# A change to a kernel

A Trainium2 kernel in raw Bass. Each change is traced through the code before it is run; then its result is given, and at the end why.

## The inputs

From the reference program:

~~~python
kernel_name = 'mk_flamingo_gated_d2_seqx_r2_f53e9f'
~~~

The reference program's inputs, by name, type and shape:

~~~text
x: float32 [8, 512, 512]
ctx_1024: float32 [8, 120, 512]
mask_BxS2_ik0: int32 [8, 120]
g_xattn: float32 [2]
g_ffn: float32 [2]
L0_xattn_W_q: float32 [512, 512]
L0_xattn_W_k: float32 [512, 512]
L0_xattn_W_v: float32 [512, 512]
L0_xattn_W_o: float32 [512, 512]
L0_ffn_Wc: float32 [512, 32, 4]
L0_ffn_bc: float32 [32, 4]
L0_ffn_W1: float32 [32, 4, 512, 32]
L0_ffn_b1: float32 [32, 4, 32]
L0_ffn_W2: float32 [32, 4, 512, 32]
L0_ffn_b2: float32 [32, 4, 512]
L1_xattn_Wq: float32 [512, 512]
L1_xattn_bq: float32 [512]
L1_xattn_Wk: float32 [512, 512]
L1_xattn_bk: float32 [512]
L1_xattn_Wv: float32 [512, 512]
L1_xattn_bv: float32 [512]
L1_xattn_Wo: float32 [512, 512]
L1_xattn_bo: float32 [512]
L1_ffn_W_r: float32 [512, 512]
L1_ffn_W_k: float32 [512, 512]
L1_ffn_W_v: float32 [512, 512]
L1_ffn_mu_r: float32 [512]
L1_ffn_mu_k: float32 [512]
~~~

## The kernel

This version passes the check below. Parts that the changes do not touch are left out, as marked.

~~~python
from collections import namedtuple
from contextlib import ExitStack
import concourse.bass as bass
import numpy as np
from concourse import mybir
ALU = mybir.AluOpType
ACT = mybir.ActivationFunctionType
AX = mybir.AxisListType
F32 = mybir.dt.float32
F32R = mybir.dt.float32r
I32 = mybir.dt.int32
P = 128
B, T, D = 8, 512, 512
S2 = 120
H, DK = 16, 32
C = D // P
NT = T // P
HJ = P // DK
# ... lines 19 to 68 left out
class Place:
    def __init__(self, nc, start, end):
        self.nc, self.here, self.end, self.at = nc, start, end, {}
    def __call__(self, name, shape, dt=F32):
        at = -(-self.here // 32) * 32
        self.here = at + 4 * int(np.prod(shape[1:]))
        assert self.here <= self.end, (name, self.here - self.end)
        self.at[name] = at
        return self.nc.alloc_sbuf_tensor_at(name, shape, dt, offset=at)
    def over(self, name, shape, other, dt=F32):
        return self.nc.alloc_sbuf_tensor_at(name, shape, dt, offset=self.at[other])
# ... lines 80 to 102 left out
def three_passes(pe, out, lhs, rhs, ready=None, begun=False):
    for c in range(C):
        if ready is not None:
            ready(c)
        (ah, al), (bh, bl) = lhs(c), rhs(c)
# ... lines 108 to 111 left out
def keys_and_values(nc, sb, sem, bank, ctx_t, weights, biases, mask, mask_t, x, kh_d, kl_d, v_d, norms_d, following):
    N = B * S2
# ... lines 114 to 117 left out
    wh, wl = [a for a, _ in w_hl], [a for _, a in w_hl]
# ... lines 119 to 123 left out
    vo = sb("kv_vo", [S2, NV, D + 1])
    bk, bv, bv_hl, low_row = sb("kv_bk", [P, C]), sb("kv_bv", [2, D]), sb("kv_bv_hl", [P, D], F32R), sb("kv_low_row", [2, 1])
    one, ones = sb("kv_one", [P, S2]), sb("kv_ones", [P, S2], F32R)
    warm = sb("kv_warm", [P, D], F32R)
    mcol_i, vm = sb("kv_mcol_i", [S2, B], I32), sb("kv_vm", [S2, B])
# ... lines 129 to 132 left out
    full = [sem(f"kv_full{i}") for i in range(NB)]
# ... lines 134 to 152 left out
    def sync(sp):
# ... lines 154 to 166 left out
        def store_v(lay, u):
            n = 8 * lay + u
            sp.wait_ge(v_done, n + 1)
            sp.dma_start(v_d[lay][u * S2:(u + 1) * S2, :], vo[:, n % NV, :]).then_inc(v_st[n % NV], 16)
# ... lines 171 to 241 left out
    def scalar(act):
# ... lines 243 to 253 left out
        for n, (lay, kind, u) in enumerate(units):
# ... lines 255 to 259 left out
            if kind == "v" and lay:
# ... lines 261 to 264 left out
                act.activation(vo[:, k, 0:D], own_bank(n)[0:S2, :], ACT.Copy, scale=vm[:, u:u + 1]).then_inc(v_done, 1)
            else:
                act.wait_ge(full[n % NB], n // NB + 1)
                if kind == "v":
# ... lines 269 to 271 left out
                    act.activation(vo[:, k, 0:D], own_bank(n)[0:S2, :], ACT.Copy).then_inc(v_done, 1)
# ... lines 273 to 285 left out
    def vector(dve):
# ... lines 287 to 291 left out
        def mask_tables():
# ... lines 293 to 295 left out
            steps.link(dve.tensor_reduce(share[:, :], held[:, :].rearrange("p (b s) -> p b s", s=S2), AX.X, ALU.add))
# ... lines 297 to 301 left out
            steps.link(dve.tensor_tensor(vm[:, :], vm[:, :], empty[0:S2, :], ALU.max))
# ... lines 303 to 327 left out
        for n, (lay, kind, u) in enumerate(units):
# ... lines 329 to 356 left out
            if n in MEANS:
                for c in MEANS[n]:
                    ins = dve.tensor_reduce(mean[:, c], craw[:, c].rearrange("p (b s) -> p b s", s=S2), AX.X, ALU.add)
# ... lines 360 to 363 left out
            if n in FILLS:
                c = FILLS[n]
                by_batch = lambda a: a.rearrange("p (b s) -> p b s", s=S2)
                if c:
                    dve.wait_ge(filled, c)
                steps.link(dve.tensor_tensor(by_batch(fill[:, :]), by_batch(dropped[:, :]),
                                             mean[:, c].unsqueeze(2).broadcast_to([P, B, S2]), ALU.mult))
# ... lines 371 to 384 left out
    def tensor(pe):
        pe.wait_ge(warmed, 1)
        for _ in range(WARM):
            pe.matmul(bank[7][:, :], warm[:, 0:P], warm[:, :], start=True, stop=True)
        for n, (lay, kind, u) in enumerate(units):
# ... lines 390 to 410 left out
            else:
                cols = slice(u * S2, (u + 1) * S2)
                if lay:
                    pe.wait_ge(bv_done, 1)
                    pe.matmul(own_bank(n)[0:S2, :], ones[:, :], bv_hl[:, :], start=True, stop=False)
                last = three_passes(pe, own_bank(n)[0:S2, :],
# ... lines 417 to 422 left out
    def banks_read(pe, left):
        pe.wait_ge(k_lo, 16 - left)
    return Engines(sync, gpsimd, scalar, vector, tensor), banks_read
class Tiles:
    def __init__(self, nc, before, rooms):
        self.nc, self.rooms, self.places = nc, rooms, {}
        self.before = {name: at for place in before for name, at in place.at.items()}
    @property
    def at(self):
        return {name: at for place in self.places.values() for name, at in place.at.items()}
# ... lines 433 to 439 left out
    def over(self, name, shape, other, dt=F32):
        return self.nc.alloc_sbuf_tensor_at(name, shape, dt, offset=self.at[other])
class Uses:
    def __init__(self, before, turn, last, after=(), first=None):
        self.before, self.turn, self.last, self.after = before, turn, last, after
        self.first = turn if first is None else first
    def n(self, i, kind, k):
        known = i is None or isinstance(i, int)
        names = {None: self.before, 0: self.first, B - 1: self.last, B: self.after}.get(i, self.turn) \
            if known else self.turn
        at = [x for x, name in enumerate(names) if name == kind][k]
        if i is None:
            return at
        at += len(self.before)
        if known and i == 0:
            return at
        if known and i == B:
            return at + len(self.first) + len(self.turn) * (B - 2) + len(self.last)
        return i * len(self.turn) + (at + len(self.first) - len(self.turn))
# ... lines 459 to 477 stand in the diff
    TW = (("t", TB), ("w", W))
    MT = (("m", M), ("t", TB))
    FOUR = (*TW, ("v", V), ("m", M))
    n_ = lambda s: f"a{lay}_{s}"
    shapes = dict(
        wqh=([P, C, D], F32R), wql=([P, C, D], F32R), woh=([P, C, D], F32R), wol=([P, C, D], F32R),
        kl=([P, C, S2], F32R), mpick=([P, C, S2], F32R), kbd=([P, C, HJ * S2], F32R), vals=([S2, D + 1], F32),
        pick=([S2, H, DK], F32), bc=([P, C, P], F32R), mx=([P, NT, HJ, DK], F32), ident=([P, P], F32),
        mhalf=([P, NT], F32), gate=([P, 2], F32), part=([P, 1], F32), stats=([P, NT, 6], F32), mv=([P, NT, 2], F32),
        mark=([P, NT + 1], F32), ve=([P, NT], F32), rstd=([P, NT], F32), qh=([P, C, T], F32R), ql=([P, C, T], F32R),
        xth=([P, C, T], F32R), xtl=([P, C, T], F32R), pr=([S2, RING, T], F32), ath=([P, C, T], F32R),
        atl=([P, C, T], F32R), pvs=([P, C, T], F32), mt=([P, T], F32R), rs=([P, TQ], F32), rx=([P, TQ], F32R),
        xn=([P, NT, D], F32), x=([P, XS, NT, D] if route else [P, XS, X_SPAN // 4], F32), xr=([P, C, T], F32), mr=([P, 2 * T], F32), wch=([P, C, ES], F32R),
        wcl=([P, C, ES], F32R), bcol=([P, 1], F32), tie=([P, G], F32), lg=([P, T], F32), gmax=([P, GB], F32),
        perm=([P, T], F32), chosen=([P, NT, ES], F32), bq=([P, C], F32), bo=([P, D], F32), b2h=([ES, D], F32R), b2s=([ES, D], F32),
        b2l=([ES, D], F32R), rp=([ES, NT, GT, D], F32), permb=([ES, T], F32R), sums=([S2, H, DK], F32),
# ... lines 494 to 500 left out
    if route:
        allot(early, "wqh wql kl mpick kbd vals pick bc mx xr wch wcl bcol tie nstats nmv nmark nve nn mt " + small)
        allot(late, "qh ql xth xtl woh wol ath pvs atl rs rx lg gmax perm chosen pr xn x")
        allot(turned_place, "mr")
    else:
        allot(early, "wqh wql xth xtl rp xn permb b2h b2l bo x qh ql pvs woh wol pr ath atl kbd kl mpick vals pick bc b2s mx "
                     "mt rs rx sums bq " + small)
    wqh, wql, woh, wol, kl, mpick, kbd, v, pick, bc, mx, ident, mhalf, gate, part, stats, mv, mark, ve, rstd, qh, ql, \
        xth, xtl, pr, ath, atl, pvs, mt, rs, rx, xn, xs = (tile[n] for n in (
            "wqh wql woh wol kl mpick kbd vals pick bc mx ident mhalf gate part stats mv mark ve rstd qh ql xth xtl pr ath "
# ... lines 511 to 524 left out
    blank = xr[:, 0, :] if route else late.over(n_("blank"), [P, C * P], n_("bc"))[:, :]
    picks = blank[:, 0:C * S2].rearrange("p (c s) -> p c s", c=C)
    xn_0 = None if route else late.over(n_("xn_0"), [P, NT, D], n_("ql"))
    names = ("s0", "s1", "s2", "s3", "v", "w", "t", "m")
    bank = dict(zip(names, eight))
    full, free = {k: sem(n_("full_" + k)) for k in names}, {k: sem(n_("free_" + k)) for k in names}
# ... lines 531 to 540 left out
    normed, step = sem(n_("normed")), sem(n_("step"))
# ... lines 542 to 552 left out
    last_turn = lambda i: isinstance(i, int) and i == B - 1
    first_turn = lambda i: isinstance(i, int) and i == 0
    next_to_last = lambda i: isinstance(i, int) and i == B - 2
    prior = lambda i: None if first_turn(i) else i - 1
# ... lines 557 to 567 left out
    def load_x(sp, j, sem_=x_in):
# ... lines 569 to 572 left out
    def load_keys(sp, j):
        cols = bass.ds(j * S2, S2)
        src = io["kh"].rearrange("(c j p) s -> j p c s", p=DK, j=HJ)
        for a in range(HJ):
            sp.dma_start(f(kbd[a * DK:(a + 1) * DK, :, a * S2:(a + 1) * S2]), src[a][:, :, cols])\
              .then_inc(kbd_in, 16)
        sp.dma_start(f(kl[:, :, :]), rows(io["kl"])[:, :, cols]).then_inc(k_in, 16)
    def load_v(sp, j):
        sp.dma_start(v[:, :], io["v"][bass.ds(j * S2, S2), :]).then_inc(v_in, 16)
# ... lines 582 to 595 left out
    def load_weights(sp):
# ... lines 597 to 599 left out
        sp.dma_start(bcol[:, :], io["bc"].rearrange("(p a) -> p a", a=1)).then_inc(c_in, 16)
# ... lines 601 to 611 left out
    def spread_rows(pool, steps, q):
        rows_of = blank.rearrange("p (g j i) -> p g j i", g=C, j=HJ)
        for d in range(2):
            steps.link(pool.affine_select(out=rows_of, in_=rows_of, compare_op=ALU.not_equal, fill=1.0,
                                          base=-DK * q - d, pattern=[[-2 * HJ, C], [-2, HJ], [0, DK]],
# ... lines 617 to 623 left out
    def constants(pool, n):
# ... lines 625 to 639 left out
        if n == 8:
            steps.link(pool.tensor_copy(bc[:, :, :], blank.rearrange("p (g n) -> p g n", g=C)))
            steps.link(pool.memset(picks, 0.0))
            for j in range(HJ):
                steps.link(pool.affine_select(out=picks, in_=picks, compare_op=ALU.not_equal, fill=1.0,
                                              base=-DK * j, pattern=[[-1, C], [0, S2]], channel_multiplier=1))
# ... lines 646 to 650 left out
    def spread_tables(pool):
        steps = Steps(pool, fchain, CONST_STEPS[0][1] - 1)
        steps.link(pool.memset(picks, 0.0))
        for j in range(HJ):
            steps.link(pool.affine_select(out=picks, in_=picks, compare_op=ALU.not_equal, fill=1.0, base=-DK * j,
                                          pattern=[[-1, C], [0, S2]], channel_multiplier=1))
# ... lines 657 to 660 left out
        steps.link(pool.tensor_copy(bc[:, :, :], blank.rearrange("p (g n) -> p g n", g=C)))
# ... lines 662 to 684 left out
            eng.tensor_tensor(lo[:, c], raw[:, c], f(hi[:, c]), ALU.subtract).then_inc(w_lo[i], 1)
    def first_norm(pool, j, cs):
        by_token = mr[:, :].rearrange("q (p a t) -> q a t p", a=2, t=NT)
        mean, rstd_ = by_token[:, 0], by_token[:, 1]
        of = lambda c: xr[:, c].rearrange("q (t p) -> q t p", p=P)
        for c in cs:
            pool.wait_ge(xr_in, 32 * (j + 1))
            pool.tensor_tensor(of(c), of(c), mean, ALU.subtract).then_inc(centred, 1)
        for c in cs:
            pool.wait_ge(centred, C * j + c + 1)
            pool.tensor_tensor(of(c), of(c), rstd_, ALU.mult).then_inc(scaled, 1)
    def first_norm_high(act, j, cs=range(C)):
        for c in cs:
            act.wait_ge(scaled, C * j + c + 1)
            act.activation(xth[:, c], xr[:, c], ACT.Copy).then_inc(xt_hi, 1)
    def first_norm_low(dve, j, cs=range(C)):
# ... lines 701 to 714 stand in the diff
            sp.wait_ge(front.cleared, 1)
            load_x(sp, 0)
        if u == 7:
            load_perm(sp, 0)
            sp.dma_start(b2[:, :], io["b2"]).then_inc(w_in[2], 16)
            load_gates(sp)
            sp.dma_start(bq[:, :], io["bq"]).then_inc(c_in, 16)
        if u == HALF_U:
            front.half_written(sp)
            for t in range(NT):
                load_experts(sp, 0, t)
            load_query_weight(sp)
        if u == HALF_U + 2:
            sp.wait_ge(const, 2)
            load_keys(sp, 0)
            sp.dma_start(bo[:, :], io["bo"].partition_broadcast(P)).then_inc(bo_in, 16)
# ... lines 731 to 741 left out
    def sync(sp):
# ... lines 743 to 757 left out
            sp.wait_ge(free["t"], TB.n(i, "chosen", 0) + 1)
            sp.dma_start(io["chosen"][:, bass.ds((i - 1) * NT, NT)], chosen[:, :, :]).then_inc(chosen_st, 16)
        def turn(i):
            last, tail = last_turn(i), route and not first_turn(i)
            ahead = not last and not (isinstance(i, int) and i == B - 2)
            if route and last:
                for k, uses in WV:
                    sp.wait_ge(full[k], uses.n(B - 2, "q", 1) + 1)
                sp.wait_ge(xn_st, 16 * (B - 2))
                sp.wait_ge(chosen_st, 16 * (B - 2))
                sp.wait_ge(x_st, 16 * (B - 3))
                after[0].load_ahead(sp, 0)
            if merge and next_to_last(i):
                sp.wait_ge(full["t"], TB.n(i, "merge", 0) + 1)
                after[0].load_x(sp, 0)
            if merge and last:
                sp.wait_ge(x_st, 16 * (B - 2))
# ... lines 775 to 781 stand in the diff
                store_normed(i)
            if route and ahead:
                sp.wait_ge(xt_lo, C * (i + 2))
                if tail:
                    sp.sem_inc(step, 1)
                    sp.wait_ge(norm_st, 16 * i)
                    sp.sem_inc(step, 1)
                load_turned(sp, i + 2)
            if merge and ahead:
                for k, uses in TW:
                    sp.wait_ge(full[k], uses.n(i, "merge", 1) + 1)
                load_perm(sp, i + 2)
                for t in range(NT):
# ... lines 795 to 801 stand in the diff
                    sp.wait_ge(x_st, 16 * i)
                    sp.sem_inc(step, 1)
                    sp.wait_ge(x_in, 16 * i)
                    sp.sem_inc(step, 1)
                load_x(sp, i + XS - 1)
            if merge and ahead:
                if not first_turn(i):
                    sp.wait_ge(x_st, 16 * i)
                    sp.sem_inc(step, 1)
                sp.wait_ge(x_in, 16 * (i + 2))
                sp.sem_inc(step, 1)
                load_x(sp, i + 2)
            if not last:
                sp.wait_ge(full["v"], V.n(i, "pv", 3) + 1)
                load_v(sp, i + 1)
            if merge and next_to_last(i):
                for k, uses in WV:
# ... lines 819 to 821 left out
            if route and ahead_by(i, 3):
                sp.wait_ge(nrstd_done, i + 1)
                sp.sem_inc(step, 1)
                sp.dma_start(io["norms"][i + 3], nn[:, :, :]).then_inc(norm_st, 16)
            if tail:
                store_perm(i)
                if last:
                    sp.wait_ge(xn_st, 16 * (B - 1))
                    after[0].load_ahead(sp, 1)
                else:
                    store_chosen(i)
            for k, uses in WV:
                sp.wait_ge(free[k], uses.n(i, "o", 1) + 1)
                sp.sem_inc(step, 1)
            sp.dma_start(tokens(io["x_out"][i]), xs[:, place_of(i)]).then_inc(x_st, 16)
        sp.wait_ge(const, 4)
        turns(sp, turn, XS - 1 if route else 2, 2)
        if route:
# ... lines 840 to 846 stand in the diff
        sp.wait_ge(x_st, 16 * B)
    def gpsimd(pool):
        if merge:
            constants(pool, 0)
        else:
            low_parts(pool, 1)
        def power(count):
            pool.wait_ge(ve_done, count + 1)
            pool.tensor_tensor(rstd[:, :], ve[:, :], mhalf[:, :], ALU.pow).then_inc(rstd_done, 1)
        def add_bias(j):
            pool.wait_ge(normed, NT * (j + 1))
            for t in range(NT):
                pool.tensor_tensor(xs[:, place_of(j), t], xs[:, place_of(j), t], bo[:, :], ALU.add)\
                    .then_inc(bo_added, 1)
        def add_experts_bias(j, ts):
            if isinstance(j, int) and j == 2 and 0 in ts:
                pool.wait_ge(b2_in, 16)
# ... lines 864 to 867 left out
        def weigh_sums(i):
            pool.wait_ge(v_in, 16 * (i + 1))
            pool.tensor_tensor(sums[:, :, :].rearrange("s h r -> s (h r)"), pick[:, :, :].rearrange("s h r -> s (h r)"),
                               v[:, D:D + 1].broadcast_to([S2, H * DK]), ALU.mult).then_inc(sums_done, 1)
# ... lines 872 to 878 left out
        def turn(i):
            last = last_turn(i)
            if route and not first_turn(i):
# ... lines 882 to 897 left out
            if merge and first_turn(i):
# ... lines 899 to 917 left out
    def scalar(act, step_of=None):
        def turned_high(i, cs):
            for c in cs:
                k, use = turned(i, c)
                act.wait_ge(full[k], use + 1)
                act.activation(xth[:, c], bank[k][:, :], ACT.Copy).then_inc(xt_hi, 1)
        def second_norm(i, cs):
            for c in cs:
                k, uses = TW[c % 2]
                act.wait_ge(full[k], uses.n(i, "ln2", c // 2) + 1)
# ... lines 928 to 944 left out
        def begin(act, n):
            if n == 45:
                act.wait_ge(c_in, 16 * 4)
                act.activation(gate[:, :], gate[:, :], ACT.Tanh).then_inc(gated, 1)
            if n in QUERIES_AFTER:
                queries(None, QUERIES_AFTER[n])
            if n == EARLY_NORM:
                first_norm_high(act, 1)
            if n == BEGUN:
                negated_max(None)
            if n == SCORED:
                for h in range(HJ):
                    k = f"s{h}"
                    act.wait_ge(full[k], S.n(None, "score", -1) + 1)
                    act.activation(pr[:, h % RING, :], bank[k][0:S2, :], ACT.Exp, scale=SCALE).then_inc(free[k], 1)
        if route and step_of is not None:
            return begin(act, step_of)
# ... lines 962 to 969 stand in the diff
                   .then_inc(free[k], 1)
            def values(g):
                act.wait_ge(full["v"], V.n(i, "pv", g) + 1)
                act.activation(pvs[:, g], bank["v"][:, :], ACT.Copy).then_inc(free["v"], 1)
            for h in range(HJ if route and first_turn(i) else 0, 8):
                exp(h)
            values(0)
            if merge and last:
                after[0].transposed(act, None, (0, 1))
            for h in range(8, 12):
                exp(h)
            values(1)
            if tail:
                second_norm(i, (0, 1))
            if merge and last:
                after[0].transposed(act, None, (2, 3))
# ... lines 986 to 990 left out
            if tail:
                second_norm(i, (2, 3))
            if first_turn(i):
                output_weights_high(act)
            if merge and not last:
                turned_high(i, range(C))
            if merge and last:
                after[0].mixes_high(act, 0, 0, (2, 3))
            values(3)
            if merge and last:
                after[0].high_parts(act, 0)
            if not last:
                queries(i, (0,))
            if merge and first_turn(i):
                for of in (2, 3):
                    front.written(act, of)
# ... lines 1007 to 1013 stand in the diff
            if not last:
                queries(i, (2,))
            if route and last:
                after[0].evict_act(act, 0, 1, range(4))
            if tail:
                choices_out(i)
            if not last:
                queries(i, (3,))
                if route and ahead_by(i, 2):
                    first_norm_high(act, i + 2)
                negated_max(i)
            if merge and last:
                after[0].tanh_gate(act)
                after[0].high_parts(act, 1)
                after[0].mixes_high(act, 0, 1)
        def behind(act, p):
# ... lines 1030 to 1057 left out
    def vector(dve, step_of=None):
# ... lines 1059 to 1071 left out
        def later_statistics(i):
            steps = Steps(dve, nchain, NCHAIN * i)
            if first_turn(i):
# ... lines 1075 to 1081 left out
        def later_variance(i):
# ... lines 1083 to 1087 left out
            if not first_turn(i):
# ... lines 1089 to 1110 left out
        def turned_low(i, j, cs):
            for c in cs:
                k, _ = turned(i, c)
# ... lines 1114 to 1132 left out
        def maxima(i, r, ts=range(NT)):
            for t in ts:
                k, use = max_bank(i, r, t)
                dve.wait_ge(full[k], use + 1)
                dve.tensor_reduce(mx[:, t, :, r], bank[k][:, 0:HJ * S2].rearrange("p (a s) -> p a s", a=HJ),
# ... lines 1138 to 1200 left out
        def turn(i):
            last, tail = last_turn(i), route and not first_turn(i)
            steps = Steps(dve, dchain, BEFORE if first_turn(i) else BEFORE + FIRST + TURN * (i - 1))
# ... lines 1204 to 1215 left out
            elif not last:
# ... lines 1217 to 1219 left out
                if first_turn(i):
# ... lines 1221 to 1226 left out
            else:
                dve.wait_ge(x_st, 16 * (B - 2))
                after[0].mixes_first(dve, 0)
            dve.wait_ge(full["m"], M.n(i, "sum", 0) + 1)
            steps.link(dve.reciprocal(rs[:, :], bank["m"][:, 0:TQ]))
            steps.link(dve.tensor_copy(rx[:, :], rs[:, :]))
            dve.scalar_tensor_tensor(out=rx[:, :], in0=f(rx[:, :]), scalar=part[:, 0:1], in1=rs[:, :],
                                     op0=ALU.mult, op1=ALU.add).then_inc(free["m"], 1)
            if route and ahead_by(i, 3):
                later_variance(i)
            if merge and next_to_last(i):
                after[0].variance_first(dve)
            if tail and not last:
                choose(steps, i)
            if not last:
                queries(j, (0,))
# ... lines 1243 to 1249 stand in the diff
                choose(steps, i)
            if not last:
                queries(j, (1, 2))
                maxima(i, 0)
                maxima(i, 1, (0, 1))
                queries(j, (3,))
                maxima(i, 1, (2, 3))
                maxima(i, 2)
            for t in range(NT):
                k, uses = WV[t % 2]
                if merge and next_to_last(i) and t == NT - 1:
                    dve.wait_ge(bo_added, NT * B)
                    after[0].norm_first(dve)
                dve.wait_ge(full[k], uses.n(i, "o", t // 2) + 1)
                if t == 0:
                    if merge:
                        dve.wait_ge(x_in, 16 * (i + 1))
                        dve.wait_ge(bo_added, NT * (i + 1))
                if route and first_turn(i) and t == 0:
# ... lines 1269 to 1293 left out
    def tensor(pe, banks_read=None, step_of=None):
        def first_norm(i, cs):
            pe.wait_ge(normed, NT * (1 if i is None else i + 2))
            for c in cs:
                k, use = turned(i, c)
                pe.wait_ge(free[k], use)
# ... lines 1300 to 1304 left out
        def second_norm(i, cs):
            pe.wait_ge(normed, NT * i)
            for c in cs:
                k, uses = TW[c % 2]
                pe.wait_ge(free[k], uses.n(i, "ln2", c // 2))
# ... lines 1310 to 1313 left out
        def first_ready(i):
            def ready(c):
                if route:
                    pe.wait_ge(xt_lo, C * (0 if i is None else i + 1) + c + 1)
                else:
                    k, use = turned(i, c)
                    pe.wait_ge(free[k], use + 1)
            return ready
        def second_ready(i):
            return lambda c: pe.wait_ge(free[TW[c % 2][0]], TW[c % 2][1].n(i, "ln2", c // 2) + 1)
# ... lines 1324 to 1327 left out
            three_passes(pe, bank[k][:, :], lambda c: (wqh[:, c, cols], wql[:, c, cols]),
                         lambda c: (xth[:, c, :], xtl[:, c, :]),
                         first_ready(i) if m == 0 else None).then_inc(full[k], 1)
        def max_tile(i, j, r, t):
            k, use = max_bank(i, r, t)
            pe.wait_ge(free[k], use)
            if t == 0:
                pe.wait_ge(q_hi, C * j + r + 1)
            pe.matmul(bank[k][:, 0:HJ * S2], qh[:, r, t * P:(t + 1) * P], kbd[:, r, :], start=True, stop=True)\
              .then_inc(full[k], 1)
        def max_rows(i):
            for t in range(NT):
                k, use = max_bank(i, C - 1, t)
                pe.wait_ge(free[k], use + 1)
            pe.wait_ge(free["t"], TB.n(i, "mt", 0))
            for t in range(NT):
                last = pe.transpose(bank["t"][:, t * P:(t + 1) * P], mx[:, t].rearrange("p a m -> p (a m)"),
# ... lines 1345 to 1366 stand in the diff
                pe.wait_ge(permb_in, 16 * (j + 1))
            pe.wait_ge(free[k], uses.n(i, "merge", t // 2))
            out, cols = bank[k], slice(t * P, (t + 1) * P)
            biased = i is not None and not first_turn(i)
            if biased:
                pe.wait_ge(rp_biased, GT * (NT * (i - 1) + t + 1))
            else:
                pe.matmul(out[:, :], permb[:, cols], b2h[:, :], start=True, stop=False, skip_group_check=True)
                pe.matmul(out[:, :], permb[:, cols], b2l[:, :], start=False, stop=False, skip_group_check=True)
                pe.wait_ge(rp_in[t], 16 * GT * (j + 1))
            for a in range(GT):
                col = t * P + a * G
                last = pe.matmul(out[a * G:(a + 1) * G, :], f(permb[:, col:col + G]), rp[:, t, a, :],
                                 start=biased, stop=True, skip_group_check=True)
            last.then_inc(full[k], 1)
        def behind(pe, p):
            if p == 20:
# ... lines 1384 to 1391 left out
            if p in MAXIMA_AT:
                r, ts = MAXIMA_AT[p]
                if p == min(MAXIMA_AT):
                    pe.wait_ge(kbd_in, 16 * HJ)
# ... lines 1396 to 1408 left out
        def begin(pe, n):
            if n == min(QUERIES_AFTER):
                pe.wait_ge(w_lo[0], C)
            if n in MAXIMA_AFTER:
                if n == min(MAXIMA_AFTER):
                    pe.wait_ge(kbd_in, 16 * HJ)
# ... lines 1415 to 1426 left out
        if step_of is not None:
            return begin(pe, step_of) if route else behind(pe, step_of)
        if route:
            banks_read(pe, 1)
        def logits(i):
            pe.wait_ge(free["t"], TB.n(i, "logits", 0))
            three_passes(pe, bank["t"][:, :], lambda c: (wch[:, c, :], wcl[:, c, :]),
                         lambda c: (ath[:, c, :], atl[:, c, :]), second_ready(i)).then_inc(full["t"], 1)
        def choices(i):
            pe.wait_ge(permed, i)
            pe.wait_ge(free["t"], TB.n(i, "chosen", 0))
            for t in range(NT):
                last = pe.transpose(bank["t"][:, t * ES:(t + 1) * ES], perm[:, t * P:(t + 1) * P], ident[:, :])
            last.then_inc(full["t"], 1)
        def turn(i):
            last_, tail = last_turn(i), route and not first_turn(i)
# ... lines 1443 to 1449 stand in the diff
                    if merge:
                        pe.wait_ge(sums_done, i + 1)
                for h in range(HJ * g, HJ * (g + 1)):
                    for q in range(C):
                        ins = pe.matmul(bank["m"][q * DK:(q + 1) * DK, 0:TQ], sums[:, h, :],
                                        pr[:, h % RING, q * TQ:(q + 1) * TQ], start=(h == 0), stop=(h == H - 1),
                                        skip_group_check=True)
                if g == C - 1:
                    ins.then_inc(full["m"], 1)
                pe.wait_ge(free["v"], V.n(i, "pv", g))
                for a in range(HJ):
                    h = HJ * g + a
                    ins = pe.matmul(bank["v"][a * DK:(a + 1) * DK, :], v[:, h * DK:(h + 1) * DK],
                                    pr[:, h % RING, :], start=True, stop=True)
# ... lines 1464 to 1470 stand in the diff
                        at = slice(q * DK, (q + 1) * DK)
                        ins = pe.matmul(bank[f"s{q}"][:, g * TQ:(g + 1) * TQ], bc[at, g, :], rx[at, :], start=True,
                                        stop=True)
                        if g == C - 1:
                            ins.then_inc(full[f"s{q}"], 1)
            if merging:
                merge_tile(i, i + 1, 0)
                merge_tile(i, i + 1, 1)
            scores(i, i, 1)
            if merging:
                merge_tile(i, i + 1, 2)
            values(0)
            if merging:
                merge_tile(i, i + 1, 3)
            if merge and last_:
# ... lines 1486 to 1491 stand in the diff
                after[0].transposes(pe, None, (2, 3))
            if tail:
                second_norm(i, (0, 1))
            scores(i, i, 3)
            values(2)
            if tail:
                second_norm(i, (2, 3))
            if merging:
                first_norm(i, range(C))
            values(3)
            if route and last_:
                after[0].gather(pe, 0, 0)
# ... lines 1504 to 1511 stand in the diff
                after[0].emptied(pe, 0, 0)
            spread()
# ... lines 1514 to 1520 stand in the diff
                queries(i, 2)
            if tail and not last_:
                choices(i)
            if not last_:
                pe.wait_ge(kbd_in, 16 * HJ * (i + 2))
                for t in range(NT):
                    max_tile(i, i + 1, 0, t)
                queries(i, 3)
                for t in range(NT):
                    max_tile(i, i + 1, 1, t)
            if first_turn(i):
                pe.wait_ge(w_lo[1], C)
            if merge and last_:
                after[0].banks_back(pe)
            for t in range(NT):
                k, uses = WV[t % 2]
                if route and last_ and t == 1:
                    choices(i)
                    after[0].emptied(pe, 0, 1)
                pe.wait_ge(free[k], uses.n(i, "o", t // 2))
                out, cols = bank[k][:, :], slice(t * P, (t + 1) * P)
                pe.wait_ge(a_lo, C * i + t + 1)
                for m in range(C):
                    pe.matmul(out, ath[:, m, cols], woh[:, m, :], start=(m == 0), stop=False)
                    pe.matmul(out, ath[:, m, cols], wol[:, m, :], start=False, stop=False)
                    ins = pe.matmul(out, atl[:, m, cols], woh[:, m, :], start=False, stop=(m == C - 1))
                    if m == C - 1:
                        ins.then_inc(full[k], 1)
                    if not last_:
                        if t < 2:
                            max_tile(i, i + 1, 2 + t, m)
                        if t == NT - 2 and m == 1:
                            max_rows(i)
                        if t == NT - 2 and m == 3:
                            scores(i, i + 1, 0)
# ... lines 1556 to 1562 stand in the diff
            after[0].gather(pe, 0, 4)
            second_norm(B, range(C))
            after[0].gather(pe, 0, 5)
            logits(B)
            after[0].gather(pe, 0, 6)
            choices(B)
            pe.wait_ge(free["t"], TB.n(B, "chosen", 0) + 1)
            after[0].gather(pe, 0, 7, xn)
    def banks_free(pe):
        for k, uses in WV:
            pe.wait_ge(free[k], uses.n(B - 1, "o", 1) + 1)
    if merge:
        return Engines(sync, gpsimd, scalar, vector, tensor), banks_free, ident, mhalf, \
            Behind(load_behind, lambda act, k: scalar(act, k), lambda dve, k: vector(dve, k),
                   lambda pe, k: tensor(pe, None, k))
    ahead = Ahead(load_weights, load_first, load_first_keys, load_second, load_output_weight, constants, first_norm, query_weights_high, query_weights_low,
                  first_norm_high, first_norm_low,
                  lambda act, n: scalar(act, n), lambda dve, n: vector(dve, n), lambda pe, n: tensor(pe, None, n))
    return Engines(sync, gpsimd, scalar, vector, tensor), ahead
def experts(nc, sb, sem, eight, io, behind):
    XQ = NTILE // 4
    WG, WE = EK // 4, 4 * EJ
    SETS, TS = NTILE // 4, 4
# ... lines 1586 to 1614 left out
    def use(n, a):
# ... lines 1616 to 1658 left out
    def sync(sp):
        for c in range(C):
            for s in range(SETS):
                for a in range(4):
                    b, n = use(SETS * c + s, a)
# ... lines 1664 to 1688 left out
    def gathered(c, s, a):
        b, _ = use(SETS * c + s, a)
# ... lines 1691 to 1696 left out
    def evict_act(act, c, s, banks):
        block_read(act, c, s)
        for a in banks:
            b, n = use(SETS * c + s, a)
# ... lines 1701 to 1703 left out
    def evict_dve(dve, c, s, banks):
        block_read(dve, c, s)
        for a in banks:
            b, n = use(SETS * c + s, a)
# ... lines 1708 to 1765 left out
    def emptied(pe, c, s):
        for a in range(4):
            b, n = use(SETS * c + s, a)
            pe.wait_ge(g_free[b], n + 1)
    def gather(pe, c, s, tokens=None):
# ... lines 1771 to 1774 left out
        for a in range(4):
            b, n = use(SETS * c + s, a)
            pe.wait_ge(g_free[b], n)
        for t in range(TS):
            for a in range(4):
                rows = slice(a * G, (a + 1) * G)
                b, _ = use(SETS * c + s, a)
                lhs = xc[c % 2][rows, TS * s + t, :] if tokens is None else tokens[rows, t, 0:P]
                ins = pe.matmul(gbank[b][:, t * ES:(t + 1) * ES], lhs,
# ... lines 1784 to 1786 left out
    def tensor(pe):
# ... lines 1788 to 1802 left out
        def results(p):
# ... lines 1804 to 1811 left out
            for a in range(EJ):
                rows, (q, c) = slice(a * EF, (a + 1) * EF), divmod(a, 2)
                b, _ = result_bank(p, q)
# ... lines 1815 to 1831 left out
    def clear(pool, numbers):
        b, n = use(2 * SETS, 0)
# ... lines 1834 to 1853 left out
def feed_forward(nc, tile, sem, eight, ident, mhalf, io):
# ... lines 1855 to 1860 left out
    def out_use(i, t):
        return 3 * i + 1 + t // 2 + (0 if last_turn(i) else 1)
    last_turn = lambda i: isinstance(i, int) and i == B - 1
# ... lines 1864 to 1879 left out
    bank = {k: eight[i] for k, i in BANK.items()}
    full, free = {k: sem(k + "_full") for k in BANK}, {k: sem(k + "_free") for k in BANK}
# ... lines 1882 to 1911 left out
    def first_token(pool):
        for k in TURN_BANK[2:4]:
            pool.sem_inc(full[k], 1)
            pool.sem_inc(free[k], 1)
# ... lines 1916 to 1922 left out
    def transposed(act, i, chunks=range(C)):
        for c in chunks:
            k, use = turned(i, c)
            act.wait_ge(full[k], use + 1)
# ... lines 1927 to 1947 left out
    def mixes(dve, steps, i, j, a, chunks=range(C)):
        for c in chunks:
            if a == 0:
                k, use = turned(i, c)
                dve.wait_ge(free[k], use + 1)
# ... lines 1953 to 1969 left out
    def transposes(pe, i, chunks=range(C)):
        pe.wait_ge(xn_done, NT * (1 if i is None else i + 2))
        for c in chunks:
            k, use = turned(i, c)
            pe.wait_ge(free[k], use)
# ... lines 1975 to 1980 left out
    def sync(sp):
        def turn(i):
            if not isinstance(i, int):
                sp.wait_ge(x_st, 16 * i)
                sp.sem_inc(stored, 1)
                sp.wait_ge(xn_done, NT * (i + 2))
                load_x(sp, i + 2)
            if last_turn(i):
# ... lines 1989 to 2002 left out
    def gpsimd(pool):
        def turn(i):
            if not last_turn(i):
# ... lines 2006 to 2011 left out
            if not last_turn(i):
# ... lines 2013 to 2017 left out
    def scalar(act):
        def turn(i):
# ... lines 2020 to 2031 left out
            if not last_turn(i):
# ... lines 2033 to 2036 left out
            for t in range(NT):
# ... lines 2038 to 2042 left out
                if not last_turn(i) and t < 2:
                    mixes_high(act, i + 1, 0, (2 + t,))
            if not last_turn(i):
# ... lines 2046 to 2050 left out
    def vector(dve):
# ... lines 2052 to 2055 left out
        def turn(i):
            steps = Steps(dve, dchain, BEFORE + TURN * i)
            if not last_turn(i):
# ... lines 2059 to 2066 left out
            if not last_turn(i):
# ... lines 2068 to 2073 left out
            for t in range(NT):
                dve.wait_ge(free[f"f_r{t % 2}"], 2 * i + t // 2 + 1)
                if last_turn(i) and t == NT - 1:
                    for h, cols in enumerate(HALVES):
                        k, use = half_bank(h)
                        dve.wait_ge(full[k], use + 1)
                        dve.scalar_tensor_tensor(out=tmp[:, t % 2, cols], in0=th[:, t, cols], scalar=1.0,
                                                 in1=bank[k][:, 0:D // 2], op0=ALU.add, op1=ALU.mult).then_inc(free[k], 1)
                        dve.wait_ge(free[k], use + 1)
# ... lines 2083 to 2093 left out
                if t == 0 and not last_turn(i):
# ... lines 2095 to 2100 left out
    def tensor(pe, banks_read):
        pe.wait_ge(w_lo[0], C)
        def turn(i):
# ... lines 2104 to 2109 left out
            banks_read(pe)
            if not last_turn(i):
# ... lines 2112 to 2121 left out
            for t in range(NT):
                cols = slice(t * P, (t + 1) * P)
                if last_turn(i) and t == NT - 1:
                    for h, of in enumerate(HALVES):
                        k, use = half_bank(h)
                        pe.wait_ge(free[k], use)
# ... lines 2128 to 2139 left out
def build(nc, a, out):
    def dram(name, shape, dt=F32):
        return nc.dram_tensor(name, shape, dt).ap()
    N = B * S2
# ... lines 2144 to 2151 left out
    first = dict(x=a["x"], x_t=a["x_t"], norms=norms_d, wq=a["q0"], wo=a["o0"], gate=a["g_xattn"][0:1],
                 gate_before=a["g_ffn"][0:1], wc=a["wc"], bc=a["bc"], tie=a["tie"], kh=kh_d[0], kl=kl_d[0],
# ... lines 2154 to 2158 left out
    with ExitStack() as ctx:
        eight = [ctx.enter_context(nc.psum_tensor(f"b{i}", [P, 512], F32)) for i in range(8)]
# ... lines 2161 to 2171 left out
        kv, banks_read = keys_and_values(nc, Place(nc, split, top), sem, eight, a["ctx_t"],
# ... lines 2173 to 2181 left out
        with nc.Block() as block:
            @block.sync
            def _(sp):
# ... lines 2185 to 2190 left out
            def _(pool):
# ... lines 2192 to 2197 left out
            def _(act):
# ... lines 2199 to 2204 left out
            def _(dve):
# ... lines 2206 to 2211 left out
            def _(pe):
                kv.tensor(pe)
                l0.tensor(pe, banks_read)
# ... lines 2215 to 2219 left out
def kernel(**inputs):
# ... lines 2221 to 2226 left out
    arrays = dict(
        x=g["x"], x_t=g["x"].transpose(0, 2, 1), ctx_t=g["ctx_1024"].reshape(B * S2, D).T, mask=g["mask_BxS2_ik0"], mask_t=g["mask_BxS2_ik0"].T,
        g_xattn=g["g_xattn"], g_ffn=g["g_ffn"],
        q0=g["L0_xattn_W_q"].T, k0=g["L0_xattn_W_k"].T, v0=g["L0_xattn_W_v"].T, o0=g["L0_xattn_W_o"].T,
        wc=g["L0_ffn_Wc"].reshape(D, ES), bc=g["L0_ffn_bc"].reshape(ES),
# ... lines 2232 to 2249 left out
~~~

## The check

Each version is built for the chip and then run in the instruction-level simulator with its race detector on. The run must end, and the outputs must be finite and agree with the reference within bounds. A version can fail by a data race, a semaphore race, a deadlock, NaN or inf, wrong values, a read of memory that it has not written, or a refusal by the build. The simulator fills memory that was never written with NaN and refuses most reads of bytes that still belong to an earlier tile.

## Change 1, to the kernel above

~~~diff
--- before.py
+++ after.py
@@ -459,19 +459,25 @@
 def attention(nc, lay, io, early, late, sem, eight, after, front=None, turned_place=None):
     route, merge = lay == 0, lay == 1
     if route:
+        FIFTH = 2
         S = Uses(["score"], ["score"] * 3 + ["bc"] + ["max"] * C + ["score"], ["score"] * 3 + ["bc"])
+        S3 = Uses(["score"], ["score"] * 2 + ["bc"] + ["max"] * C + ["score"], ["score"] * 2 + ["bc"])
         V = Uses(["q"] * 2, ["pv"] * C + ["q"] * 2 + ["o"] * 2, ["pv"] * C + ["o"] * 2)
-        W = Uses(["q"] * 2, ["ln2"] * 2 + ["q"] * 2 + ["o"] * 2, ["ln2"] * 2 + ["o"] * 2, ["ln2"] * 2,
-                 ["q"] * 2 + ["o"] * 2)
+        W = Uses(["q"] * 2, ["score"] + ["ln2"] * 2 + ["q"] * 2 + ["o"] * 2, ["score"] + ["ln2"] * 2 + ["o"] * 2, ["ln2"] * 2,
+                 ["score"] + ["q"] * 2 + ["o"] * 2)
         TB = Uses(["max"] * 8 + ["mt"], ["ln2"] * 2 + ["logits", "chosen", "mt"], ["ln2"] * 2 + ["logits", "chosen"],
                   ["ln2"] * 2 + ["logits", "chosen"], ["mt"])
     else:
+        FIFTH = 3
         S = Uses(["score"], ["score"] * 3 + ["ln1", "bc"] + ["max"] * C + ["score"],
                  ["score"] * 3 + ["bc"])
+        S3 = Uses(["score"], ["score"] * 2 + ["ln1", "bc"] + ["max"] * C + ["score"],
+                  ["score"] * 3 + ["bc"])
         V = Uses(["ln1"] + ["q"] * 2, ["pv"] * C + ["q"] * 2 + ["o"] * 2, ["pv"] * C + ["o"] * 2)
-        W = Uses(["merge"] * 2 + ["ln1"] + ["q"] * 2, ["merge"] * 2 + ["q"] * 2 + ["o"] * 2, ["o"] * 2)
+        W = Uses(["merge"] * 2 + ["ln1"] + ["q"] * 2, ["merge"] * 2 + ["score"] + ["q"] * 2 + ["o"] * 2, ["o"] * 2)
         TB = Uses(["merge"] * 2 + ["ln1"] + ["max"] * 8 + ["mt"], ["merge"] * 2 + ["mt"], [])
     M = Uses(([] if route else ["ln1"]) + ["max"] * 8, ["sum"], ["sum"])
+    SB = (S, S, S, S3)
     XS = 3 if merge else 5
     TQ = T // 4
     WV = (("w", W), ("v", V))
@@ -701,14 +707,21 @@
         for c in cs:
             dve.wait_ge(xt_hi, C * j + c + 1)
             dve.tensor_tensor(xtl[:, c], xr[:, c], f(xth[:, c]), ALU.subtract).then_inc(xt_lo, 1)
+    def score_bank(i, g, b):
+        fifth = not (merge and last_turn(i))
+        if g == FIFTH and b == HJ - 1 and fifth:
+            return "w", W.n(i, "score", 0)
+        if g == 0:
+            return f"s{b}", SB[b].n(i, "score", -1)
+        return f"s{b}", SB[b].n(i, "score", g - 1 - (b == HJ - 1 and g > FIFTH and fifth))
     def max_bank(i, r, t):
         if i is None:
             k, uses = MT[t % 2]
             return k, uses.n(None, "max", 2 * r + t // 2)
-        return f"s{t}", S.n(i, "max", r)
+        return f"s{t}", SB[t].n(i, "max", r)
     def turned(i, c):
         if i is not None:
-            return f"s{c}", S.n(i, "ln1", 0)
+            return f"s{c}", SB[c].n(i, "ln1", 0)
         return FOUR[c][0], FOUR[c][1].n(None, "ln1", 0)
     def load_behind(sp, u):
         if u is None:
@@ -775,7 +788,7 @@
                 sp.wait_ge(full["v"], V.n(i, "pv", 3) + 1)
                 after[0].load_weight(sp, 1)
                 after[0].load_x(sp, 1)
-                sp.wait_ge(full["s3"], S.n(i, "bc", 0) + 1)
+                sp.wait_ge(full["s3"], S3.n(i, "bc", 0) + 1)
                 after[0].load_weight(sp, 2)
             if tail:
                 sp.wait_ge(normed, NT * i)
@@ -795,7 +808,10 @@
                     load_experts(sp, i + 2, t)
             if not last:
                 for b in range(HJ):
-                    sp.wait_ge(full[f"s{b}"], S.n(i, "score", 2) + 1)
+                    k, use = score_bank(i, C - 1, b)
+                    sp.wait_ge(full[k], use + 1)
+                    if b == HJ - 2:
+                        sp.sem_inc(step, 1)
                 load_keys(sp, i + 1)
             if route and ahead_by(i, XS - 1):
                 if tail:
@@ -840,7 +856,7 @@
             sp.wait_ge(normed, NT * B)
             store_normed(B)
             sp.wait_ge(xn_st, 16 * B)
-            sp.wait_ge(full["s3"], S.n(B - 1, "bc", 0) + 1)
+            sp.wait_ge(full["s3"], S3.n(B - 1, "bc", 0) + 1)
             after[0].load_ahead(sp, 2)
             store_perm(B)
             sp.wait_ge(perm_st, 16 * B)
@@ -962,8 +978,9 @@
         def turn(i):
             last, tail = last_turn(i), route and not first_turn(i)
             def exp(h):
-                g, k = h // HJ, f"s{h % HJ}"
-                act.wait_ge(full[k], (S.n(i, "score", g - 1) if g else S.n(prior(i), "score", -1)) + 1)
+                g = h // HJ
+                k, use = score_bank(i if g else prior(i), g, h % HJ)
+                act.wait_ge(full[k], use + 1)
                 if g >= 2:
                     act.wait_ge(full["v"], V.n(i, "pv", g - 2) + 1)
                 act.activation(pr[:, h % RING, :], bank[k][0:S2, :], ACT.Exp, scale=SCALE)\
@@ -1007,7 +1024,7 @@
             if route and last:
                 after[0].evict_act(act, 0, 0, range(4))
             for q in range(C):
-                act.wait_ge(free[f"s{q}"], S.n(i, "bc", 0) + 1)
+                act.wait_ge(free[f"s{q}"], SB[q].n(i, "bc", 0) + 1)
                 act.activation(quarter(ath, q), quarter(pvs, q), ACT.Copy).then_inc(a_hi, 1)
                 if not last and q == 1:
                     queries(i, (1,))
@@ -1243,7 +1260,7 @@
             dve.wait_ge(free["v"], V.n(i, "pv", C - 1) + 1)
             for q in range(C):
                 k, part_of = f"s{q}", quarter(pvs, q)
-                dve.wait_ge(full[k], S.n(i, "bc", 0) + 1)
+                dve.wait_ge(full[k], SB[q].n(i, "bc", 0) + 1)
                 dve.tensor_tensor(part_of, bank[k][:, :].rearrange("p (g n) -> p g n", g=C), part_of, ALU.mult)\
                    .then_inc(free[k], 1)
             if route and last:
@@ -1345,22 +1362,23 @@
                                     ident[:, :])
             last.then_inc(full["t"], 1)
         def scores(i, j, g):
-            use = S.n(i, "score", g - 1)
             if g == 0:
                 pe.wait_ge(k_in, 16 * (j + 1))
                 for k, uses in WV:
                     pe.wait_ge(free[k], uses.n(i, "q", 1) + 1)
             for b in range(HJ):
-                pe.wait_ge(free[f"s{b}"], use)
+                k, use = score_bank(i, g, b)
+                pe.wait_ge(free[k], use)
             for n, rhs in enumerate((qh[:, g], ql[:, g], qh[:, g], mt[:, :])):
                 if g == 0 and n == 3:
                     pe.wait_ge(free["t"], TB.n(i, "mt", 0) + 1)
                 for b in range(HJ):
                     at = slice(b * DK, (b + 1) * DK)
                     lhs = kbd[at, g, b * S2:(b + 1) * S2] if n < 2 else (kl if n == 2 else mpick)[at, g, :]
-                    ins = pe.matmul(bank[f"s{b}"][0:S2, :], lhs, rhs[at], start=(n == 0), stop=(n == 3))
+                    k, _ = score_bank(i, g, b)
+                    ins = pe.matmul(bank[k][0:S2, :], lhs, rhs[at], start=(n == 0), stop=(n == 3))
                     if n == 3:
-                        ins.then_inc(full[f"s{b}"], 1)
+                        ins.then_inc(full[k], 1)
         def merge_tile(i, j, t):
             k, uses = TW[t % 2]
             if t == 0:
@@ -1443,7 +1461,8 @@
             merging = merge and not last_
             def values(g):
                 for b in range(HJ):
-                    pe.wait_ge(free[f"s{b}"], (S.n(i, "score", g - 1) if g else S.n(prior(i), "score", -1)) + 1)
+                    k, use = score_bank(i if g else prior(i), g, b)
+                    pe.wait_ge(free[k], use + 1)
                 if g == 0:
                     pe.wait_ge(free["m"], M.n(i, "sum", 0))
                     pe.wait_ge(v_in, 16 * (i + 1))
@@ -1464,7 +1483,7 @@
                 ins.then_inc(full["v"], 1)
             def spread():
                 for g in range(C):
-                    pe.wait_ge(free[f"s{g}"], S.n(i, "bc", 0))
+                    pe.wait_ge(free[f"s{g}"], SB[g].n(i, "bc", 0))
                 pe.wait_ge(free["m"], M.n(i, "sum", 0) + 1)
                 for g in range(C):
                     for q in range(C):
@@ -1486,6 +1505,8 @@
                 pe.wait_ge(free["t"], TB.n(B - 2, "mt", 0) + 1)
                 pe.wait_ge(free["w"], W.n(B - 2, "o", 1) + 1)
                 after[0].transposes(pe, None, (0, 1))
+            if route and first_turn(i):
+                banks_read(pe, 0)
             scores(i, i, 2)
             values(1)
             if merge and last_:
@@ -1504,8 +1525,6 @@
             if tail:
                 pe.wait_ge(e_lo, 1)
                 logits(i)
-            if route and first_turn(i):
-                banks_read(pe, 0)
             if not last_:
                 queries(i, 0)
             if route and last_:
@@ -1514,7 +1533,7 @@
             if route and last_:
                 pe.wait_ge(free["v"], V.n(i, "pv", C - 1) + 1)
                 for g in range(2):
-                    pe.wait_ge(free[f"s{g}"], S.n(i, "bc", 0) + 1)
+                    pe.wait_ge(free[f"s{g}"], SB[g].n(i, "bc", 0) + 1)
                 after[0].gather(pe, 0, 1)
             if not last_:
                 queries(i, 1)
@@ -1556,7 +1575,7 @@
         turns(pe, turn)
         if route:
             for g in range(2, 4):
-                pe.wait_ge(free[f"s{g}"], S.n(B - 1, "bc", 0) + 1)
+                pe.wait_ge(free[f"s{g}"], SB[g].n(B - 1, "bc", 0) + 1)
             pe.wait_ge(free["v"], V.n(B - 1, "o", 1) + 1)
             after[0].gather(pe, 0, 2)
             after[0].gather(pe, 0, 3)
~~~

### Trace

1. Hunks in order.
- Use lists: adds `FIFTH` (2 for route, 3 for merge), a list `S3` for bank s3, "score" entries in `W`, and `SB`.
- `score_bank`, `max_bank`, `turned`: names and counts of s0..s3 and w.
- SP: `S3` in the "bc" waits; `load_keys` waits through `score_bank`, with a new `sp.sem_inc(step, 1)` after b = 2.
- ACT: `exp` reads the bank that `score_bank` names; the "bc" waits go through `SB`.
- DVE: "bc" waits through `SB`.
- PE: `scores`, `values`, `spread` and the tail waits; `banks_read(pe, 0)` moves from after `logits` to before `scores(i, i, 2)`.

2. Does the route count of s3 match the issue order? In a middle turn s3 gets scores 1 and 3, then bc, four max, score 0 of the next turn: 8 uses. `S3` turn is `["score"] * 2 + ["bc"] + ["max"] * C + ["score"]`, also 8. `score_bank(i, 1, 3)` gives index 0, g = 2 gives w, and g = 3 gives 3 - 1 - 1 = 1. With one "before" use, turn 0 has score 1 at use 1, score 3 at use 2, bc at 3, max at 4..7, next score at 8. Turn 1 begins at 8 + 1 = 9. The last turn has score, score, bc: 57, 58, 59. Each use waits for `free` equal to its own number, so the sequence has no hole.

3. Does the route count of w match? Turn 0: score, q, q, o, o after two "before" q uses: numbers 2, 3, 4, 5, 6. Turn 1: score 7, ln2 8 and 9, q 10 and 11, o 12 and 13. By `n`, at = 2 for "score", plus 5 - 7, plus 1 * 7 = 7. It agrees. Last turn i = 7: 49 + 2 - 2 = 49, and turn 6 ends at 42 + 6 = 48. For i = B the ln2 uses start at 2 + 5 + 7 * 6 + 5 = 54; the last turn holds 49..53. PE order is `scores(i, i, 2)`, `values(1)`, `second_norm(i, (0, 1))`, so score comes before ln2 as listed.

4. Merge counts. Turn: merge tiles 1 and 3 on w, then `scores(i, i, 3)` whose b = 3 goes to w, then q, q, o, o: 7, as listed. `before` is 5 long, so turn 0 has merge 5, 6, score 7, q 8, 9, o 10, 11; turn 1 starts at 12. s3 in a turn: scores 1 and 2, ln1, bc, four max, score: 9. In the last turn `fifth` is False, so g = 3 gives index 2 on s3, and the last list has `["score"] * 3 + ["bc"]`. The feed-forward transposes placed in that turn therefore never meet a score on w. A symbolic i makes `last_turn` False, which is right for middle turns.

5. Is g = 0 sound? `score_bank(prior(i), 0, b)` takes `SB[b].n(..., "score", -1)`; for turn 0 prior is None and the index is 0. The unchanged ACT line in `begin` uses `S.n(None, "score", -1)`, also 0, equal to the `S3` value. `scores(i, i + 1, 0)` is not called in the last turn, where -1 would name another score.

6. Can the first use of w in route turn 0 overwrite a bank that the key/value phase still reads? The start waits only for `banks_read(pe, 1)`, k_lo 15. The moved call waits `k_lo >= 16` immediately before `scores(i, i, 2)`, so the last key unit's DVE read precedes w's write. ACT readers of that phase: `scores(0, 0, 2)` also waits `free["s0"] >= 2`, met by `exp(4)` inside ACT's turn 0, after its key/value work in that queue. PSUM notes say ScalarE is strict FIFO. k_lo comes from earlier DVE work that needs nothing from turn 0, so the earlier wait closes no cycle.

7. Deadlock on route w? `scores(i, i, 2)` needs the o of turn i - 1 on w (t = 2) freed by DVE. `values(0)` of the same turn already waits for `free["v"]` past t = 3, which DVE takes after t = 2. Then `second_norm` c = 1 waits for `exp(11)`. ACT does exp 8..11 before `values(1)`; `exp(11)` needs full w and pv 0, both issued earlier on PE. PE's `values(1)` needs exp 4..7 and the pv 0 eviction, which ACT does before exp 8. No cycle.

8. Deadlock on merge w? `scores(i, i, 3)` needs merge tile 3 on w evicted. The merge evicting lines are left out. What the printed lines show is that `first_norm`, before `values(3)`, waits for `normed`, and DVE's wait for the sum on "m" (signalled only in `values(3)`) stands after the block `elif not last`. The eviction has to precede `normed`, so it cannot need `values(3)`. Whether it needs anything between `scores(3)` and `first_norm`, such as ACT's exp 12..15, is not shown; nothing printed suggests it.

9. Who can satisfy the new waits? `values(2)` on route waits `free["w"] >= score + 1` after the ln2 write to w has already waited for the same number, so a later ln2 increment cannot stand in for the exp. `exp` waits `full["w"]`, and the next full needs PE to see the exp's free first. Each w use is released once by its reader, with `then_inc(free[k], 1)` following the new bank name in `exp`.

10. Does `load_keys` still wait for every reader of `kbd` and `kl`? On route it waits for full of score 3 on s0..s3, s3 at its second score. On merge it waits for s0, s1, s2 and w. The matmul with n = 3 of each b carries the increment; b = 3 is last, and the TensorE notes say matmuls complete in program order. `step` is incremented with no printed wait on it, so one more increment on the same engine shifts nothing seen.

11. Are bounds and readers of the reused bank right? The score fills `bank[k][0:S2, :]`, one bank of 512 fp32, and starts with `start=(n == 0)`. The first-matmul flag clears w's written bits over the quadrants; the previous occupant is already freed, and no other group is open on w between n = 0 and n = 3. The four matmuls of w interleave only with other banks.

12. Does any s3 wait keep the old count? ln1 goes through `turned`, max through `max_bank`, bc through `SB[q]`, `SB[g]` or `S3` on SP, PE, ACT and DVE. An old count on s3 would be too large by one per turn; no printed one remains. In the route last turn, `gather(pe, 0, 0)` follows `values(3)`, which waits for all four banks' score 3; the w score was released before ln2.

13. Weighing: no fault found. The riskiest new access is the score written to w in route turn 0, closed by the moved `banks_read(pe, 0)` and `pe.wait_ge(free[k], use)`. The remaining doubt is the left-out merge eviction and a possible hidden use of `S` on s3. The forecast is a pass.

Verdict before the run: it passes the check (chance of passing: 83 in 100).

### Result

The version passed the check. It also gave the right result on a Trainium2 chip.

## Why change 1 passed

A near version failed with a data race:

~~~text
PsumBankConflict: PSUM bank conflict (core 0): PE WRITE(b5) and the earlier DVE READ(b5) both use PSUM bank 5, partitions 0-31, and nothing orders them: the earlier instruction is DVE instruction #148 and engine PE is only synchronized with DVE instructions through #147.
[cut]
~~~

From that version to this one:

~~~diff
--- before.py
+++ after.py
@@ -811,4 +811,6 @@
                     k, use = score_bank(i, C - 1, b)
                     sp.wait_ge(full[k], use + 1)
+                    if b == HJ - 2:
+                        sp.sem_inc(step, 1)
                 load_keys(sp, i + 1)
             if route and ahead_by(i, XS - 1):
@@ -1504,4 +1506,6 @@
                 pe.wait_ge(free["w"], W.n(B - 2, "o", 1) + 1)
                 after[0].transposes(pe, None, (0, 1))
+            if route and first_turn(i):
+                banks_read(pe, 0)
             scores(i, i, 2)
             values(1)
@@ -1522,6 +1526,4 @@
                 pe.wait_ge(e_lo, 1)
                 logits(i)
-            if route and first_turn(i):
-                banks_read(pe, 0)
             if not last_:
                 queries(i, 0)
~~~

The place most easily broken is the first score on bank w in turn 0 of the route layer. The eight PSUM banks are shared with the key/value phase, and w takes `W.n(0, "score", 0)`, which is 2, so `pe.wait_ge(free[k], use)` only covers the two "q" uses before it. It says nothing of the DVE reads that the key/value phase still makes.

The line that covers those is `banks_read(pe, 0)`, that is `pe.wait_ge(k_lo, 16 - left)` with 16. It now stands directly before `scores(i, i, 2)`. At the head of `tensor`, `banks_read(pe, 1)` leaves one reader open.

The near version had the call only after `logits(i)`, so the w score was issued first. Its message fits: PE writes b5 while synchronized with DVE "only ... through #147", one instruction short of the reader #148. The printed lines make b5 bank w: "w" stands at index 5 of `names`, which is zipped with `eight`, and the tensors of `eight` are named `b0` to `b7`. The message does not say which read #148 is, but the only wait that differs between the two versions is the moved one on `k_lo`, so it is a read that `k_lo` at 16 covers. The rule that two engines must not use one bank and quadrant unordered comes from the message and the PSUM skill page.

The extra `sp.sem_inc(step, 1)` between waits also differs; the message shows nothing about it.

The trace in hindsight. The forecast was right. Step 6 decided it: the moved `banks_read(pe, 0)` waits for 16 before w is written, and the near run shows the race without it. Recounts hold: w before turn 0 is 2 uses, turn 0 is 2..6, turn 1 starts at 7, the last turn is 49..53, ln2 of B at 54; s3 turn 0 is 1..8, the last 57..59; merge w 5..11, next 12. Step 8 rested on left-out merge lines, and step 6 partly on left-out key/value readers; the pass settles both for the simulator, and the stated chip result for the chip. Step 12's doubt of an unseen old `S` count on s3 is likewise settled. Step 10 left the purpose of the added `step` increment open; no run isolates it.

To carry over. When a change makes a shared PSUM bank's first use earlier in a phase, check that the wait for the previous phase's last reader of that bank moves ahead of it too, because the bank's own free count does not include that reader.
